# A change to a kernel

A Trainium2 kernel in raw Bass. Each change is traced through the code before it is run; then its result is given, and at the end why.

## The inputs

From the reference program:

~~~python
kernel_name = 'mk_audio_tower_d1_tok_audfeat2048_r4_dc79f2'
~~~

The reference program's inputs, by name, type and shape:

~~~text
x: float32 [32, 256, 512]
L0_tok_Wqkv: float32 [1536, 512]
L0_tok_b_qkv: float32 [1536]
L0_tok_Wout: float32 [512, 512]
L0_tok_b_out: float32 [512]
L0_attn_Wq: float32 [512, 512]
L0_attn_bq: float32 [512]
L0_attn_Wkv: float32 [512, 256]
L0_attn_bkv: float32 [256]
L0_attn_Wo: float32 [512, 512]
L0_attn_bo: float32 [512]
L0_ffn_router_w: float32 [8, 512]
L0_ffn_w1: float32 [8, 512, 256]
L0_ffn_w2: float32 [8, 512, 256]
L0_ffn_w3: float32 [8, 256, 512]
~~~

## The kernel

This version passes the check below. Parts that the changes do not touch are left out, as marked.

~~~python
import numpy as np
import concourse.bass as bass
from concourse import mybir
from contextlib import ExitStack
F32, F32R, BF16, U32 = mybir.dt.float32, mybir.dt.float32r, mybir.dt.bfloat16, mybir.dt.uint32
ACT, ALU, AX = mybir.ActivationFunctionType, mybir.AluOpType, mybir.AxisListType
P = 128
D = 512
KT = D // P
NH, HD = 16, 32
NG = 4
SEG = 64
T = 32 * P
NTILE = T // P
PAIR = 2 * P
NPAIR = NTILE // 2
SCALE = 1.0 / float(np.sqrt(HD))
EPS = 1e-5
NE = 8
NBLOCK = 2 * T // P + NE - 1
TAIL = (NBLOCK - 1) // 4 * 4
I32 = mybir.dt.int32
XROW = D + 2
W = KT * 3 * D
EXP12 = KT * D
EXP3 = 2 * D
EARLY = (0, 1, 2, 3, 7)
def dilated_attention(nc, x_pairs, wqkv, bqk, bv, wout, bout, bo_sb, h1_dram, h1b_dram, h1_stored, h1_out, next_h1, wa_parts, ident, early_loads, wb, wb_parts,
                      chunks, chunk_parts, halves_dram):
    ctx = ExitStack()
    with ctx:
        sb = lambda name, shape, dt=F32: ctx.enter_context(nc.sbuf_tensor("a_" + name, shape, dt))
        sem = lambda name: ctx.enter_context(nc.semaphore("a_" + name))
        bank = [ctx.enter_context(nc.psum_tensor(f"a_bank{i}", [P, 512], F32)) for i in range(8)]
# ... lines 35 to 66 left out
        v_full, v_taken = sem("v_full"), sem("v_taken")
# ... lines 68 to 74 left out
        h1b_done, h1b_stored = sem("h1b_done"), [sem(f"h1b_stored{a}") for a in range(2)]
        chunk_in, chunk_hi_done, chunk_lo_done, chunk_stored = sem("chunk_in"), sem("chunk_hi_done"), sem("chunk_lo_done"), sem("chunk_stored")
        cuts = [slice(0, PAIR), slice(PAIR, D), slice(D, 2 * D), slice(2 * D, 3 * D)]
        stage = [w_stage[:, :, c] for c in cuts] + [wo_stage[:, :, :]]
        his = [w_hi[:, :, c] for c in cuts] + [wo_hi[:, :, :]]
        los = [w_lo[:, :, c] for c in cuts] + [wo_lo[:, :, :]]
        block = ctx.enter_context(nc.Block())
        @block.sync
        def _(sp):
            sp.dma_start(x_raw[:], x_pairs[0, 0:1].rearrange("o p k t -> (o p) k t")).then_inc(x_in, 16)
            for c in range(4):
                sp.dma_start(stage[c], wqkv[:, :, cuts[c]]).then_inc(w_in[c], 16)
                if c == 0:
                    sp.dma_start(bqk_raw[:], bqk).then_inc(consts_in, 16)
                    sp.dma_start(bv_sb[:], bv).then_inc(consts_in, 16)
                    sp.dma_start(bout_sb[:], bout).then_inc(consts_in, 16)
            sp.dma_start(stage[4], wout).then_inc(w_in[4], 16)
            for dst, src in early_loads:
                sp.dma_start(dst, src).then_inc(early_in, 16)
            def store(p, a):
                sp.wait_ge(h1_done, 2 * p + a + 1)
                sp.dma_start(h1_dram[bass.ds((2 * p + a) * P, P), :], h1[a][:]).then_inc(h1_stored[a], 16)
            def store_b(p, a):
                sp.wait_ge(h1b_done, 2 * p + a + 1)
                sp.dma_start(h1b_dram[bass.ds((2 * p + a) * P, P), :], h1b[a][:]).then_inc(h1b_stored[a], 16)
            def load(p):
                sp.wait_ge(x_split, p)
                sp.dma_start(x_raw[:], x_pairs[0, bass.ds(p, 1)].rearrange("o p k t -> (o p) k t")).then_inc(x_in, 16)
            load(1)
            sp.wait_ge(w_split, 4)
            for c in range(3):
                sp.dma_start(wb_parts[c][0], wb[c]).then_inc(wb_in[c], 16)
            load(2)
            store(0, 0)
            store(0, 1)
            with sp.Fori(2, NPAIR - 1) as p:
                load(p + 1)
                store_b(p - 2, 0)
                store_b(p - 2, 1)
                store(p - 1, 0)
                store(p - 1, 1)
            for a in range(2):
                sp.wait_ge(h1_stored[a], 16 * (NPAIR - 2))
            sp.dma_start(next_h1, h1_dram[0:P, :]).then_inc(next_h1_in, 16)
            for p in (NPAIR - 2, NPAIR - 1):
                store_b(p - 1, 0)
                store_b(p - 1, 1)
                store(p, 0)
                store(p, 1)
            store_b(NPAIR - 1, 0)
            store_b(NPAIR - 1, 1)
            sp.wait_ge(next_h1_in, 16)
            sp.wait_ge(early_in, 16 * len(early_loads))
            sp.wait_ge(wb_in[2], 16)
            for a in range(2):
                sp.wait_ge(h1_stored[a], 16 * NPAIR)
                sp.wait_ge(h1b_stored[a], 16 * NPAIR)
        @block.gpsimd
        def _(pool):
            pool.memset(k_blk[:], 0.0).then_inc(zeroed, 1)
            def split(p):
                pool.wait_ge(x_in, 16 * (p + 1))
                pool.sem_inc(pool_held, 1)
                pool.tensor_copy(x_hi[:], x_raw[:]).then_inc(x_hi_done, 1)
                pool.wait_ge(x_hi_done, p + 1)
                pool.tensor_tensor(x_lo[:], x_raw[:], x_hi[:].bitcast(F32), ALU.subtract).then_inc(x_split, 1)
            def add_bo(p):
                for a in range(2):
                    pool.wait_ge(h1_done, 2 * p + a + 1)
                    if not isinstance(p, int) or p > 0:
                        pool.wait_ge(h1b_stored[a], 16 * p)
                    pool.sem_inc(pool_held, 1)
                    pool.tensor_tensor(h1b[a][:], h1[a][:], bo_sb[:], ALU.add).then_inc(h1b_done, 1)
            def load_chunk(c):
                pool.dma_start(chunk_raw, chunks[bass.ds(c, 1)].rearrange("o p n -> (o p) n")).then_inc(chunk_in, 16)
            def split_chunk(c, more):
                pool.wait_ge(chunk_in, 16 * (c + 1))
                if not isinstance(c, int) or c > 0:
                    pool.wait_ge(chunk_stored, 2 * 16 * c)
                pool.sem_inc(pool_held, 1)
                pool.tensor_copy(chunk_hi, chunk_raw).then_inc(chunk_hi_done, 1)
                pool.wait_ge(chunk_hi_done, c + 1)
                pool.tensor_tensor(chunk_lo, chunk_raw, chunk_hi.bitcast(F32), ALU.subtract).then_inc(chunk_lo_done, 1)
                pool.wait_ge(chunk_lo_done, c + 1)
                pool.sem_inc(pool_held, 1)
                for half, src in enumerate((chunk_hi, chunk_lo)):
                    pool.dma_start(halves_dram[half, bass.ds(c, 1)].rearrange("o p n -> (o p) n"), src.bitcast(F32)).then_inc(chunk_stored, 16)
                if more:
                    load_chunk(c + 1)
            pool.wait_ge(v_full, 2)
            split(1)
            pool.wait_ge(w_split, 4)
            load_chunk(0)
            pool.wait_ge(early_in, 16 * len(early_loads))
            with pool.Fori(2, NPAIR) as p:
                pool.wait_ge(v_full, 2 * p)
                split(p)
                add_bo(p - 2)
                for k in range(2):
                    split_chunk(2 * (p - 2) + k, True)
            for c in range(2):
                raw, hi, lo = wb_parts[c]
                pool.wait_ge(wb_in[c], 16)
                pool.tensor_copy(hi, raw).then_inc(wb_hi_done, 1)
                pool.wait_ge(wb_hi_done, c + 1)
                pool.tensor_tensor(lo, raw, hi.bitcast(F32), ALU.subtract).then_inc(wb_split, 1)
            add_bo(NPAIR - 2)
            for c in range(2 * (NPAIR - 2), NTILE):
                split_chunk(c, c < NTILE - 1)
            add_bo(NPAIR - 1)
            pool.wait_ge(chunk_stored, 2 * 16 * NTILE)
        @block.scalar
        def _(act):
            for c in range(5):
                act.wait_ge(w_in[c], 16)
                nc.scalar.copy(his[c], stage[c]).then_inc(w_hi_done, 1)
            act.wait_ge(scaled_bias, 1)
            act.wait_ge(zeroed, 3)
            def take_qk(p):
                for i in range(2):
                    act.wait_ge(qk_full, 4 * p + i + 1)
                    for ft in (2 * i, 2 * i + 1):
                        last = nc.scalar.activation(q_T[:, ft, :], bank[i][:, (ft % 2) * PAIR:(ft % 2 + 1) * PAIR],
                                                    ACT.Identity, bias=bqk_sb[:, ft:ft + 1], scale=SCALE)
                    last.then_inc(q_taken, 1)
                for i in range(2):
                    act.wait_ge(qk_full, 4 * p + i + 3)
                    for ft in (2 * i, 2 * i + 1):
                        for h in range(4):
                            r = slice(HD * h, HD * h + HD)
                            src = bank[2 + i][r, (ft % 2) * PAIR:(ft % 2 + 1) * PAIR]
                            last = nc.scalar.activation(k_blk[r, :, ft, h % 2, :], src.rearrange("p (s k) -> p s k", s=4),
                                                        ACT.Identity, bias=bqk_sb[r, 4 + ft:5 + ft])
                    last.then_inc(k_taken, 1)
            def exps(p, a, i):
                act.wait_ge(max_done, 4 * p + 2 * a + i + 1)
                for h in range(8 * i, 8 * i + 8):
                    last = nc.scalar.activation(probs[a][:, h, :], bank[2 * a + i][:, (h % 8) * SEG:(h % 8 + 1) * SEG],
                                                ACT.Exp, bias=neg_max[a][:, h:h + 1], accum_out=sums[a][:, h:h + 1])
                last.then_inc(exp_done, 1)
            def y_high(p, a):
                act.wait_ge(pv_full, 2 * p + a + 1)
                nc.scalar.copy(y_hi[a][:].rearrange("p k t -> p (k t)"), bank[5][:]).then_inc(y_hi_done, 1)
            def iteration(p, new, old):
                if new:
                    take_qk(p)
                if old:
                    y_high(p - 1, 0)
                if new:
                    exps(p, 0, 0)
                if old:
                    y_high(p - 1, 1)
                if new:
                    exps(p, 0, 1)
                    exps(p, 1, 0)
                    exps(p, 1, 1)
            iteration(0, True, False)
            with act.Fori(1, NPAIR) as p:
                iteration(p, True, True)
            iteration(NPAIR, False, True)
# ... lines 235 to 289 left out
            def iteration(p, new, old, first_old=False):
                if old:
                    scale_probs(p - 1, 0)
                    take_probs_T(p - 1, 0)
                    scale_probs(p - 1, 1)
                if new:
                    take_v(p, 0, old)
                if old:
                    y_low(p - 1, 0)
                    take_probs_T(p - 1, 1)
                if new:
                    maxima(p, 0)
                    maxima(p, 1)
                if new:
                    take_v(p, 1, old)
                if old:
                    y_low(p - 1, 1)
                if old:
                    take_out(p - 1, 0, first_old)
                    take_out(p - 1, 1, first_old)
# ... lines 310 to 387 left out
            def iteration(p, new, old, first_old=False):
                if new:
                    project_qk(p, not old)
                if old:
                    transpose_probs(p - 1, 0, first_old)
                if new:
                    project_v(p, 0, not old)
                if old:
                    weigh_values(p - 1, 0)
                if new:
                    project_v(p, 1, not old)
                if old:
                    transpose_probs(p - 1, 1, first_old)
                if new:
                    scores(p, 0)
                    scores(p, 1)
                if old:
                    weigh_values(p - 1, 1)
                    project_out(p - 1, 0, new)
                    project_out(p - 1, 1, new)
# ... lines 408 to 413 left out
def causal_attention(nc, h1_dram, h1b_dram, h1, h1_stored, wb_parts, small, h2_dram, xn_dram, logits, next_small):
    ctx = ExitStack()
    with ctx:
        sb = lambda name, shape, dt=F32: ctx.enter_context(nc.sbuf_tensor("b_" + name, shape, dt))
        sem = lambda name: ctx.enter_context(nc.semaphore("b_" + name))
        bank = [ctx.enter_context(nc.psum_tensor(f"b_bank{i}", [P, 512], F32)) for i in range(8)]
        (_, wq_hi, wq_lo), (_, wkv_hi, wkv_lo), (wo_stage, _, _) = wb_parts
        wo_hi, wo_lo = sb("wo_hi", [P, KT, D], F32R), sb("wo_lo", [P, KT, D], F32R)
        ident, mask_f, cos_sb, sin_sb, bq_sb, bk_sb, bv_sb, router_sb = (small[n] for n in ("ident", "mask", "cos", "sin", "bq", "bk", "bv_col", "router"))
# ... lines 423 to 456 left out
        y_done, y_hi_done, y_lo_done, wo_full = sem("y_done"), sem("y_hi_done"), sem("y_lo_done"), sem("wo_full")
        h2_done, h2_stored, xn2_stored = sem("h2_done"), sem("h2_stored"), sem("xn2_stored")
        xn2_T_full, xn2_T_taken = sem("xn2_T_full"), sem("xn2_T_taken")
        logits_full, logits_taken = sem("logits_full"), sem("logits_taken")
        dve_held, pool_held = sem("dve_held"), sem("pool_held")
        known = lambda t: isinstance(t, int)
        block = ctx.enter_context(nc.Block())
        @block.sync
        def _(sp):
            def load_h1(t):
                sp.wait_ge(xn1_done, t)
                sp.dma_start(h1, h1_dram[bass.ds(t * P, P), :]).then_inc(h1_in, 16)
            def load_residual(t):
                if not known(t) or t > 0:
                    sp.wait_ge(h2_done, t)
                sp.dma_start(resid[:], h1b_dram[bass.ds(t * P, P), :]).then_inc(resid_in, 16)
            def store_h2(t):
                sp.wait_ge(h2_done, t + 1)
                sp.dma_start(h2_dram[bass.ds(t * P, P), :], h2[:]).then_inc(h2_stored, 16)
            def store_xn2(t):
                sp.wait_ge(xn2_done, t + 1)
                sp.dma_start(xn_dram[bass.ds(t * P, P), 0:D], xn2[:]).then_inc(xn2_stored, 16)
            for a in range(2):
                sp.wait_ge(h1_stored[a], 16 * NPAIR)
            load_h1(1)
            load_residual(0)
            for dst, src in next_small:
                sp.dma_start(dst, src).then_inc(small_in, 16)
            load_h1(2)
            load_h1(3)
            def iteration(t, more_h1):
                store_h2(t - 2)
                load_residual(t - 1)
                if more_h1:
                    load_h1(t + 2)
                store_xn2(t - 2)
            with sp.Fori(2, NTILE - 2) as t:
                iteration(t, True)
            for t in range(NTILE - 2, NTILE + 1):
                iteration(t, False)
            store_h2(NTILE - 1)
            store_xn2(NTILE - 1)
            sp.wait_ge(h2_stored, 16 * NTILE)
            sp.wait_ge(xn2_stored, 16 * NTILE)
            sp.wait_ge(small_in, 16 * len(next_small))
            sp.wait_ge(resid_in, 16 * NTILE)
        @block.gpsimd
        def _(pool):
            pool.memset(minus_half[:], -0.5).then_inc(zeroed, 1)
            pool.wait_ge(zeroed, 1)
            def rstd(t, var, out, var_done, done):
                pool.wait_ge(var_done, t + 1)
                pool.tensor_tensor(out[:], var[:], minus_half[:], ALU.pow).then_inc(done, 1)
            def rotate(t):
                pool.wait_ge(k_taken, t + 1)
                half = HD // 2
                for a, b in ((0, half), (half, 0)):
                    last = pool.tensor_tensor(rope_s[:, :, a:a + half], qk[:, :, b:b + half],
                                              sin_sb[:, a:a + half].unsqueeze(1).to_broadcast([P, NH + NG, half]), ALU.mult)
                last.then_inc(sin_done, 1)
            def spread_recip(t):
                pool.wait_ge(recip_done, t + 1)
                pool.sem_inc(pool_held, 1)
                pool.tensor_copy(recip_d[:].rearrange("p j g d -> p g j d"),
                                 recip[:].rearrange("p (g j) -> p g j", j=4).unsqueeze(3).to_broadcast([P, NG, 4, HD])).then_inc(spread, 1)
            def move_v(t):
                pool.wait_ge(v_taken, t + 1)
                if not known(t) or t > 0:
                    pool.wait_ge(pv_full, t)
                pool.sem_inc(pool_held, 1)
                pool.tensor_copy(v[:], v_next[:]).then_inc(v_moved, 1)
            def iteration(i, new, mid, late, next_norm):
                if next_norm:
                    rstd(i + 1, var1, rstd1, var1_done, rstd1_done)
                if new:
                    rotate(i)
                if mid:
                    spread_recip(i - 1)
                if late:
                    rstd(i - 2, var2, rstd2, var2_done, rstd2_done)
                if new:
                    move_v(i)
            rstd(0, var1, rstd1, var1_done, rstd1_done)
            iteration(0, True, False, False, True)
            iteration(1, True, True, False, True)
            with pool.Fori(2, NTILE - 1) as i:
                iteration(i, True, True, True, True)
            iteration(NTILE - 1, True, True, True, False)
            iteration(NTILE, False, True, True, False)
            iteration(NTILE + 1, False, False, True, False)
# ... lines 547 to 553 left out
            def xT_high(t):
                act.wait_ge(xT_full, t + 1)
                nc.scalar.copy(xT_hi[:].rearrange("p k t -> p (k t)"), bank[4][:]).then_inc(xT_hi_done, 1)
# ... lines 557 to 578 left out
            def take_recip_T(t):
                act.wait_ge(rT_full, t + 1)
                nc.scalar.copy(recip_T[:], bank[4][:]).then_inc(rT_taken, 1)
# ... lines 582 to 584 left out
            def take_xn2_T(t):
                act.wait_ge(xn2_T_full, t + 1)
                nc.scalar.copy(xn2_T[:].rearrange("p k t -> p (k t)"), bank[7][:]).then_inc(xn2_T_taken, 1)
            def iteration(i, new, mid, routed, next_norm):
                if new:
                    take_v(i)
                if routed:
                    take_xn2_T(i - 3)
                if mid:
                    take_probs_T(i - 1)
                    take_recip_T(i - 1)
                if new:
                    take_qT_kT(i)
                if next_norm:
                    xT_high(i + 1)
                if mid:
                    y_high(i - 1)
                if new:
                    exps(i)
# ... lines 604 to 631 left out
            def norm_h1(t):
                norm(t, xn1, h1, mv1, rstd1, rstd1_done, xn1_done)
# ... lines 634 to 681 left out
            def iteration(i, new, mid, late, routed, next_norm):
                if new:
                    take_q(i)
                if next_norm:
                    stats_of_h1(i + 1)
                if new:
                    take_k(i)
                if mid:
                    reciprocals(i - 1)
                if next_norm:
                    norm_h1(i + 1)
                if new:
                    rope(i)
                if late:
                    residual_sum(i - 2)
                    stats_of_h2(i - 2)
                if routed:
                    take_logits(i - 3)
                if mid:
                    scale_y(i - 1)
                if next_norm:
                    xT_low(i + 1)
                if mid:
                    y_low(i - 1)
                if late:
                    norm_h2(i - 2)
                if new:
                    maxima(i)
# ... lines 710 to 734 left out
            def transpose_x(t):
                pe.wait_ge(xn1_done, t + 1)
                if not known(t) or t > 1:
                    pe.wait_ge(rT_taken, t - 1)
                elif t == 1:
                    pe.wait_ge(q_taken, 1)
                for kt in range(KT):
                    last = nc.tensor.transpose(bank[4][:, kt * P:(kt + 1) * P], xn1[:, kt * P:(kt + 1) * P], ident[:])
                last.then_inc(xT_full, 1)
# ... lines 744 to 825 left out
            def iteration(i, new, mid, late, routed, next_norm):
                if new:
                    project(i)
                if routed:
                    transpose_xn2(i - 3)
                if late:
                    project_out(i - 2)
                if routed:
                    route(i - 3, new)
                if mid:
                    transpose_probs(i - 1)
                    transpose_recip(i - 1, new)
                if new:
                    transpose_qk(i)
                if mid:
                    weigh_values(i - 1)
                if next_norm:
                    transpose_x(i + 1)
                if new:
                    scores(i)
# ... lines 846 to 856 left out
def routed_experts(nc, logits, in_row_buf, halves_dram, halves, w3, small, xn_dram, out_dram):
    ctx = ExitStack()
    with ctx:
        sb = lambda name, shape, dt=F32: ctx.enter_context(nc.sbuf_tensor("d_" + name, shape, dt, side="right"))
        rb = lambda name, shape, dt=F32: ctx.enter_context(nc.sbuf_tensor("c_" + name, shape, dt))
        sem = lambda name: ctx.enter_context(nc.semaphore("d_" + name))
        bank = [ctx.enter_context(nc.psum_tensor(f"d_bank{i}", [P, 512], F32)) for i in range(8)]
        ident, before, expert_m8, expert_low, rows_full, part_1, part_pad, assign_ik, col = (small[n] for n in NEXT_TABLES)
        before_16, ones = rb("before_16", [P, P], BF16), rb("ones", [P, P], BF16)
        zero = sb("zero", [P, D])
        TE = [P, NTILE, NE]
        top = [rb(f"top{k}", [P, NTILE]) for k in range(2)]
        hit, hit_m8 = rb("hit", TE), rb("hit_m8", TE)
        choice = rb("choice", [P, NTILE])
# ... lines 871 to 887 left out
        unused, token = rb("unused", [P, NBLOCK]), rb("token", [P, NBLOCK])
        index_f = rb("index_f", [P, 2, NBLOCK])
        index = sb("index", [P, 2, NBLOCK], U32)
        which = sb("which", [P, NBLOCK, 2])
        done_cmp, expert_f = rb("done_cmp", [1, NBLOCK, NE]), rb("expert_f", [1, NBLOCK])
        expert = sb("expert", [1, NBLOCK], U32)
        idx_in = [sb(f"idx_in{i}", [P, 1], U32) for i in range(4)]
        idx_out = [sb(f"idx_out{i}", [P, 1], U32) for i in range(2)]
        xg = [sb(f"xg{i}", [P, XROW]) for i in range(4)]
        wsel = [sb(f"wsel{i}", [P, 2]) for i in range(2)]
        wg = [sb(f"wg{i}", [P, 1]) for i in range(2)]
        xg_T_hi, xg_T_lo = sb("xg_T_hi", [P, KT, P], F32R), sb("xg_T_lo", [P, KT, P], F32R)
        gate = [sb(f"gate{i}", [P, PAIR]) for i in range(2)]
        hidden = [sb(f"hidden{i}", [P, PAIR]) for i in range(2)]
# ... lines 902 to 904 left out
        zeroed, pad_rows = sem("zeroed"), sem("pad_rows")
# ... lines 906 to 910 left out
        experts_known, parts_marked = sem("experts_known"), sem("parts_marked")
        ones_ready, blocks_marked, tiles_marked = sem("ones_ready"), sem("blocks_marked"), sem("tiles_marked")
        pool_held = sem("pool_held")
        idx_in_done, idx_out_done = sem("idx_in_done"), sem("idx_out_done")
        xg_in = [sem(f"xg_in{i}") for i in range(4)]
        wsel_done, wg_done = sem("wsel_done"), sem("wg_done")
        xg_T_full, xg_T_hi_done, xg_T_taken = sem("xg_T_full"), sem("xg_T_hi_done"), sem("xg_T_taken")
        up_full, gate_done, hidden_done = sem("up_full"), sem("gate_done"), sem("hidden_done")
        hidden_T_full, hidden_T_taken = sem("hidden_T_full"), sem("hidden_T_taken")
        down_full, y_done, added = sem("down_full"), sem("y_done"), sem("added")
        halves_flat = halves.rearrange("p s h n -> p (s h n)")
        A = 2 * NTILE
        CHUNKS = 4
        part = lambda c: slice(c * (A // CHUNKS), (c + 1) * (A // CHUNKS))
        block = ctx.enter_context(nc.Block())
        @block.sync
        def _(sp):
            sp.wait_ge(zeroed, 1)
            sp.dma_start(out_dram[T:T + P, :], zero[:]).then_inc(pad_rows, 16)
            sp.wait_ge(weights_ready, 1)
            sp.dma_start(xn_dram.rearrange("(i p) n -> p i n", p=P)[:, :, D:XROW], weights[:]).then_inc(weights_out, 16)
            for e in range(NE):
                sp.wait_ge(halves_in[e], 2 * 16)
                sp.sem_inc(experts_loaded, 1)
        @block.scalar
        def _(act):
            act.wait_ge(gap_ready, 1)
            nc.scalar.activation(exp_gap[:], gap[:], ACT.Exp).then_inc(exp_gap_done, 1)
            act.wait_ge(blocks_marked, 1)
            for c in range(CHUNKS):
                nc.scalar.activation(marks[:, part(c), 0], in_blk[:, part(c)], ACT.Copy, scale=part_1[:]).then_inc(parts_marked, 1)
            def take_x(b):
                act.wait_ge(xg_T_full, b + 1)
                nc.scalar.copy(xg_T_hi[:].rearrange("p k t -> p (k t)"), bank[0][:]).then_inc(xg_T_hi_done, 1)
            def gate_of(b, par):
                act.wait_ge(up_full, b + 1)
                nc.scalar.activation(gate[par][:], bank[2 + par][:, 0:PAIR], ACT.Silu).then_inc(gate_done, 1)
            def take_hidden(b):
                act.wait_ge(hidden_T_full, b + 1)
                nc.scalar.copy(hidden_T[:].rearrange("p k t -> p (k t)"), bank[4][:, 0:PAIR]).then_inc(hidden_T_taken, 1)
            def iteration(b, par, up, down, nxt):
                if down:
                    take_hidden(b - 1)
                if up:
                    gate_of(b, par)
                if nxt:
                    take_x(b + 1)
            take_x(0)
            iteration(0, 0, True, False, True)
            with act.Fori(0, TAIL // 2) as u:
                b = 2 * u + 1
                iteration(b, 1, True, True, True)
                iteration(b + 1, 0, True, True, True)
            for b in range(TAIL + 1, NBLOCK):
                iteration(b, b % 2, True, True, b < NBLOCK - 1)
            iteration(NBLOCK, NBLOCK % 2, False, True, False)
        @block.gpsimd
        def _(pool):
            def load_halves(e):
                for half in range(2):
                    pool.dma_start(halves[:, e, half].rearrange("p (k n) -> p k n", k=KT),
                                   halves_dram[half, e * KT:(e + 1) * KT].rearrange("k p n -> p k n")).then_inc(halves_in[e], 16)
            pool.memset(zero[:], 0.0).then_inc(zeroed, 1)
            pool.memset(ones[:], 1.0).then_inc(ones_ready, 1)
            pool.memset(chosen[:, NTILE], 0.0).then_inc(ones_ready, 1)
            pool.tensor_copy(before_16[:], before[:]).then_inc(ones_ready, 1)
            for e in EARLY:
                load_halves(e)
            pool.wait_ge(blocks_marked, 1)
            for c in range(CHUNKS):
                pool.tensor_tensor(marks[:, part(c), 1], in_blk[:, part(c)], assign_ik[:, part(c)].unsqueeze(2).to_broadcast([P, A // CHUNKS, NBLOCK]), ALU.mult).then_inc(tiles_marked, 1)
            pool.wait_ge(routed, 1)
            pool.wait_ge(weights_out, 16)
            pool.wait_ge(pad_rows, 16)
            def gather(b, slot):
                pool.tensor_copy(idx_in[slot][:], index[:, 0, bass.ds(b, 1)]).then_inc(idx_in_done, 1)
                pool.wait_ge(idx_in_done, b + 1)
                pool.sem_inc(pool_held, 1)
                pool.indirect_dma_start(xg[slot][:], None, xn_dram, bass.IndirectOffsetOnAxis(idx_in[slot][:, 0:1], 0)).then_inc(xg_in[slot], 16)
            def scatter(b, par):
                pool.tensor_copy(idx_out[par][:], index[:, 1, bass.ds(b, 1)]).then_inc(idx_out_done, 1)
                pool.wait_ge(idx_out_done, b + 1)
                pool.wait_ge(y_done, b + 1)
                if not isinstance(b, int) or b > 0:
                    pool.wait_ge(added, 16 * b)
                pool.sem_inc(pool_held, 1)
                pool.indirect_dma_start(out_dram, bass.IndirectOffsetOnAxis(idx_out[par][:, 0:1], 0), y[par][:], None,
                                        compute_op=ALU.add).then_inc(added, 16)
            for b in range(4):
                gather(b, b)
            pool.wait_ge(experts_known, 1)
            for e in sorted(set(range(NE)) - set(EARLY)):
                load_halves(e)
            def four(u):
                for k in range(4):
                    scatter(4 * u + k, k % 2)
                    gather(4 * u + k + 4, k)
            four(0)
            with pool.Fori(1, TAIL // 4 - 1) as u:
                four(u)
            for b in range(TAIL - 4, NBLOCK):
                scatter(b, b % 2)
                if b + 4 < NBLOCK:
                    gather(b + 4, b % 4)
            pool.wait_ge(added, 16 * NBLOCK)
        @block.vector
        def _(dve):
            steps = [0]
            def step(instruction):
                steps[0] += 1
                instruction.then_inc(route, 1)
                dve.wait_ge(route, steps[0])
            V = nc.vector
# ... lines 1024 to 1035 left out
            V.tensor_tensor(gap[:], top[1][:], top[0][:], ALU.subtract).then_inc(gap_ready, 1)
            V.tensor_tensor(chosen[:, 0:NTILE], onehot[:, :, 0], onehot[:, :, 1], ALU.add).then_inc(chosen_ready, 1)
            dve.wait_ge(exp_gap_done, 1)
            step(V.tensor_scalar(denom[:], exp_gap[:], 1.0, None, ALU.add))
            step(V.reciprocal(weights[:, :, 0], denom[:]))
            V.tensor_tensor(weights[:, :, 1], weights[:, :, 0], exp_gap[:], ALU.mult).then_inc(weights_ready, 1)
            dve.wait_ge(ranked, 1)
            ranks = bank[0][:, 0:(NTILE + 1) * NE].rearrange("p (i e) -> p i e", e=NE)
# ... lines 1044 to 1055 left out
            step(V.tensor_copy(row_f[:], row_i[:]))
            V.tensor_tensor(in_blk[:], blk_f[:].unsqueeze(2).to_broadcast([P, A, NBLOCK]), col[:, 0:NBLOCK].unsqueeze(1).to_broadcast([P, A, NBLOCK]), ALU.is_equal).then_inc(blocks_marked, 1)
            for c in range(CHUNKS):
                V.tensor_tensor(in_row[:, part(c)], row_f[:, part(c)].unsqueeze(2).to_broadcast([P, A // CHUNKS, P]),
                                col[:].unsqueeze(1).to_broadcast([P, A // CHUNKS, P]), ALU.is_equal).then_inc(marks_ready, 1)
            dve.wait_ge(list_full, 1)
            step(V.tensor_copy(listed[:].rearrange("p a b -> p (a b)"), bank[5][:, 0:2 * NBLOCK]))
# ... lines 1063 to 1065 left out
            step(V.scalar_tensor_tensor(token[:], tile_f[:], float(P), listed[:, 0], ALU.mult, ALU.add))
            step(V.tensor_scalar(token[:], token[:], -1.0, None, ALU.add))
            V.tensor_scalar(index_f[:, 0], token[:], 0.0, None, ALU.max)
            step(V.scalar_tensor_tensor(which[:, :, 1], tile_f[:], -2.0, listed[:, 1], ALU.mult, ALU.add))
            V.tensor_scalar(which[:, :, 0], which[:, :, 1], -1.0, 1.0, ALU.mult, ALU.add)
            step(V.tensor_scalar(unused[:], listed[:, 0], 0.0, None, ALU.is_equal))
            step(V.scalar_tensor_tensor(index_f[:, 1], unused[:], part_pad[:], token[:], ALU.mult, ALU.add))
            V.tensor_copy(index[:], index_f[:]).then_inc(routed, 1)
            step(V.tensor_tensor(done_cmp[:], last_b[0:1, :].unsqueeze(1).to_broadcast([1, NBLOCK, NE]), col[0:1, 0:NBLOCK].unsqueeze(2).to_broadcast([1, NBLOCK, NE]), ALU.is_le))
            step(V.tensor_reduce(expert_f[:], done_cmp[:], AX.X, ALU.add))
            step(V.tensor_scalar(expert_f[:], expert_f[:], float(NE - 1), None, ALU.min))
            V.tensor_copy(expert[:], expert_f[:]).then_inc(experts_known, 1)
            def x_low(b):
                dve.wait_ge(xg_T_hi_done, b + 1)
                V.tensor_tensor(xg_T_lo[:].rearrange("p k t -> p (k t)"), bank[0][:], xg_T_hi[:].rearrange("p k t -> p (k t)").bitcast(F32), ALU.subtract).then_inc(xg_T_taken, 1)
            def hidden_of(b, par):
                dve.wait_ge(gate_done, b + 1)
                V.tensor_tensor(hidden[par][:], gate[par][:], bank[2 + par][:, PAIR:2 * PAIR], ALU.mult).then_inc(hidden_done, 1)
            def weigh(b, par, slot):
                dve.wait_ge(xg_in[slot], 4 * (b - slot) + 16)
                V.tensor_tensor(wsel[par][:], xg[slot][:, D:XROW], which[:, bass.ds(b, 1), :].rearrange("p b k -> p (b k)"), ALU.mult).then_inc(wsel_done, 1)
                dve.wait_ge(wsel_done, b + 1)
                V.tensor_reduce(wg[par][:], wsel[par][:], AX.X, ALU.add).then_inc(wg_done, 1)
                dve.wait_ge(wg_done, b + 1)
                dve.wait_ge(down_full, b + 1)
                if not isinstance(b, int) or b > 1:
                    dve.wait_ge(added, 16 * (b - 1))
                V.tensor_scalar(y[par][:], bank[6 + par][:], wg[par][:], None, ALU.mult).then_inc(y_done, 1)
            def iteration(b, k, up, down, nxt):
                if up:
                    hidden_of(b, k % 2)
                if nxt:
                    x_low(b + 1)
                if down:
                    weigh(b - 1, (k + 1) % 2, (k + 3) % 4)
# ... lines 1101 to 1110 left out
        def _(pe):
# ... lines 1112 to 1120 left out
                pe.wait_ge(tiles_marked, c + 1)
                pe.wait_ge(parts_marked, c + 1)
                for a in range(*part(c).indices(A)):
                    last = nc.tensor.matmul(bank[5][:, 0:2 * NBLOCK], in_row[:, a], marks[:, a].rearrange("p c b -> p (c b)"), start=a == 0, stop=a == A - 1)
            last.then_inc(list_full, 1)
            pe.wait_ge(routed, 1)
            pe.wait_ge(experts_known, 1)
            def transpose_x(b, slot):
                pe.wait_ge(xg_in[slot], 4 * (b - slot) + 16)
                if not isinstance(b, int) or b > 0:
                    pe.wait_ge(xg_T_taken, b)
                for kt in range(KT):
                    last = nc.tensor.transpose(bank[0][:, kt * P:(kt + 1) * P], xg[slot][:, kt * P:(kt + 1) * P], ident[:])
                last.then_inc(xg_T_full, 1)
            def expert_of(b):
                return pe.value_load(expert[0:1, bass.ds(b, 1)], min_val=0, max_val=NE - 1)
            def up(b, par, e):
                pe.wait_ge(experts_loaded, e + 1)
                pe.wait_ge(xg_T_taken, b + 1)
# ... lines 1140 to 1147 left out
                last.then_inc(up_full, 1)
            def transpose_hidden(b, par):
                pe.wait_ge(hidden_done, b + 1)
                for ft in range(2):
                    last = nc.tensor.transpose(bank[4][:, ft * P:(ft + 1) * P], hidden[par][:, ft * P:(ft + 1) * P], ident[:])
                last.then_inc(hidden_T_full, 1)
            def down(b, par, e):
                pe.wait_ge(hidden_T_taken, b + 1)
                if not isinstance(b, int) or b > 1:
                    pe.wait_ge(y_done, b - 1)
                for ft in range(2):
                    last = nc.tensor.matmul(bank[6 + par][:], hidden_T[:, ft], w3[:, bass.ds(e * EXP3 + ft * D, D)], start=ft == 0, stop=ft == 1)
                last.then_inc(down_full, 1)
            def iteration(b, k, is_up, is_down, nxt, e_before=None):
                e = expert_of(b) if is_up else None
                if is_down:
                    transpose_hidden(b - 1, (k + 1) % 2)
                if is_up:
                    up(b, k % 2, e)
                if nxt:
                    transpose_x(b + 1, (k + 1) % 4)
                if is_down:
                    down(b - 1, (k + 1) % 2, e_before)
                return e
# ... lines 1172 to 1183 left out
def shape_constants():
    f = lambda a: np.ascontiguousarray(a, dtype=np.float32)
    p = np.arange(P)
    inv_freq = (1.0 / 10000.0 ** (np.arange(0, HD, 2, dtype=np.float32) / np.float32(HD))).astype(np.float32)
    angles = np.arange(P, dtype=np.float32)[:, None] * inv_freq
    sin, cos = np.sin(angles), np.cos(angles)
    e = np.arange(NE)
    rows = lambda a: f(np.broadcast_to(a, (P,) + a.shape))
    return {
        "ident": f(np.eye(P)),
        "mask": f(np.where(p[None, :] <= p[:, None], 0.0, -1e30)),
        "cos": f(np.concatenate([cos, cos], axis=1)),
        "sin": f(np.concatenate([-sin, sin], axis=1)),
        "before": f(p[:, None] < p[None, :]),
        "expert_m8": rows(e - 8.0),
        "expert_low": rows((e[None, :] < e[:, None]).astype(np.float32)),
        "rows_full": rows(np.arange(NTILE) * float(P)),
        "part_1": f(p[:, None] + 1),
        "part_pad": f(p[:, None] + T + 1),
        "assign_ik": rows(np.arange(2 * NTILE) * 1.0),
        "col": rows(p * 1.0),
    }
SMALL = {"ident": [P, P], "mask": [P, P], "cos": [P, HD], "sin": [P, HD], "bq": [P, D], "bk": [P, P], "bv_col": [P, 1], "bo": [P, D], "router": [P, KT, NE]}
TABLES = {"before": [P, P], "expert_m8": [P, NE], "expert_low": [P, NE, NE], "rows_full": [P, NTILE], "part_1": [P, 1], "part_pad": [P, 1],
          "assign_ik": [P, 2 * NTILE], "col": [P, P]}
NEXT_TABLES = ("ident",) + tuple(TABLES)
def build(nc, a, out):
    h1_dram = nc.dram_tensor("h1_dram", (T, D), F32).ap()
    h1b_dram = nc.dram_tensor("h1b_dram", (T, D), F32).ap()
    xn_dram = nc.dram_tensor("xn_dram", (T, XROW), F32).ap()
    with ExitStack() as ctx:
        base = (nc.sbuf_base + 31) // 32 * 32
        arena = ctx.enter_context(nc.sbuf_tensor("weights_arena", [P, 4 * W], F32))
        small = {n: ctx.enter_context(nc.sbuf_tensor("small_" + n, shape, F32, side="right")) for n, shape in {"ident": [P, P], **TABLES}.items()}
        over_arena = lambda name, at, n: nc.alloc_sbuf_tensor_at(name, [P, KT, n], F32R, offset=base + 4 * at)
        in_arena = lambda at, n: arena[:, at:at + KT * n].rearrange("p (k n) -> p k n", k=KT)
        raw, split = 2 * W, 3 * W
        wb_parts = [
            (in_arena(raw, D), over_arena("wq_hi", split, D)[:], over_arena("wq_lo", split + KT * D, D)[:]),
            (in_arena(raw + KT * D, PAIR), over_arena("wkv_hi", split + 2 * KT * D, PAIR)[:], over_arena("wkv_lo", split + 2 * KT * D + KT * PAIR, PAIR)[:]),
            (in_arena(raw + KT * (D + PAIR), D), None, None),
        ]
        wa_parts = (in_arena(raw, 3 * D), over_arena("wqkv_hi", 0, 3 * D)[:], over_arena("wqkv_lo", W, 3 * D)[:])
        spare = raw + KT * (2 * D + PAIR)
        assert spare + 2 * D <= 3 * W
        chunk_parts = (arena[:, spare:spare + D], nc.alloc_sbuf_tensor_at("chunk_hi", [P, D], F32R, offset=base + 4 * (spare + D))[:])
        halves_dram = nc.dram_tensor("halves_dram", (2, NTILE, P, D), F32).ap()
        w3 = arena[:, 0:NE * EXP3]
        halves = nc.alloc_sbuf_tensor_at("halves", [P, NE, 2, EXP12], F32R, offset=base + 4 * NE * EXP3)[:]
        assert NE * EXP3 + 3 * D <= 2 * W and NE * (EXP3 + 2 * EXP12) * 4 <= nc.sbuf_usable_end - base
        loads = lambda names: [(small[n][:], a[n]) for n in names]
        attention_ctx = ExitStack()
        small.update({n: attention_ctx.enter_context(nc.sbuf_tensor("small_" + n, shape, F32)) for n, shape in SMALL.items() if n != "ident"})
        h1_out = [attention_ctx.enter_context(nc.sbuf_tensor(f"h1_out{i}", [P, D], F32)) for i in range(2)]
        next_h1 = attention_ctx.enter_context(nc.sbuf_tensor("next_h1", [P, D], F32))[:]
        h1_stored = [ctx.enter_context(nc.semaphore(f"h1_stored{i}")) for i in range(2)]
        with nc.sbuf_tensor("chunk_lo", [P, D], F32R) as chunk_lo:
            dilated_attention(nc, a["x_pairs"], a["wqkv"], a["bqk"], a["bv"], a["wout"], a["bout"], small["bo"], h1_dram, h1b_dram, h1_stored, h1_out, next_h1,
                              wa_parts, small["ident"], loads(SMALL), (a["wq"], a["wkv"], a["wo"]), wb_parts, a["w12"], chunk_parts + (chunk_lo[:],), halves_dram)
        logits = ctx.enter_context(nc.sbuf_tensor("logits", [P, NTILE * NE], F32, side="right"))
        causal_attention(nc, h1_dram, h1b_dram, next_h1, h1_stored, wb_parts, small, out, xn_dram, logits,
                         loads(TABLES) + [(w3.rearrange("p (e n) -> p e n", e=NE), a["w3"].rearrange("e p n -> p e n"))])
        attention_ctx.close()
        in_row_buf = ctx.enter_context(nc.sbuf_tensor("in_row_buf", [P, T], F32, side="right"))
        routed_experts(nc, logits, in_row_buf, halves_dram, halves, w3, small, xn_dram, out)
# ... lines 1249 to 1277 left out
def kernel(**inputs):
    import concourse.bacc as bacc
    from concourse.bass_utils import run_bass_kernel_spmd
    nc = bacc.Bacc("TRN2", target_bir_lowering=False, num_devices=1)
    arrays = {**laid_out(**inputs), **shape_constants()}
    aps = {n: nc.dram_tensor(n, a.shape, mybir.dt.from_np(a.dtype), kind="ExternalInput").ap() for n, a in arrays.items()}
    out = nc.dram_tensor("out", (T + P, D), F32, kind="ExternalOutput").ap()
    build(nc, aps, out)
    r = run_bass_kernel_spmd(nc, [arrays], core_ids=[0])
    return r.results[0]["out"][:T].reshape(NTILE, P, D)
~~~

## The check

Each version is built for the chip and then run in the instruction-level simulator with its race detector on. The run must end, and the outputs must be finite and agree with the reference within bounds. A version can fail by a data race, a semaphore race, a deadlock, NaN or inf, wrong values, a read of memory that it has not written, or a refusal by the build. The simulator fills memory that was never written with NaN and refuses most reads of bytes that still belong to an earlier tile.

## Change 1, to the kernel above

~~~diff
--- before.py
+++ after.py
@@ -78,7 +78,7 @@
         stage = [w_stage[:, :, c] for c in cuts] + [wo_stage[:, :, :]]
         his = [w_hi[:, :, c] for c in cuts] + [wo_hi[:, :, :]]
         los = [w_lo[:, :, c] for c in cuts] + [wo_lo[:, :, :]]
-        block = ctx.enter_context(nc.Block())
+        block = ctx.enter_context(nc.Block(no_gpsimd_drain=True))
         @block.sync
         def _(sp):
             sp.dma_start(x_raw[:], x_pairs[0, 0:1].rearrange("o p k t -> (o p) k t")).then_inc(x_in, 16)
@@ -166,21 +166,25 @@
             pool.wait_ge(w_split, 4)
             load_chunk(0)
             pool.wait_ge(early_in, 16 * len(early_loads))
-            with pool.Fori(2, NPAIR) as p:
-                pool.wait_ge(v_full, 2 * p)
-                split(p)
-                add_bo(p - 2)
-                for k in range(2):
-                    split_chunk(2 * (p - 2) + k, True)
             for c in range(2):
                 raw, hi, lo = wb_parts[c]
                 pool.wait_ge(wb_in[c], 16)
                 pool.tensor_copy(hi, raw).then_inc(wb_hi_done, 1)
                 pool.wait_ge(wb_hi_done, c + 1)
                 pool.tensor_tensor(lo, raw, hi.bitcast(F32), ALU.subtract).then_inc(wb_split, 1)
+            def prepare(p, first_chunk, count):
+                pool.wait_ge(v_full, 2 * p)
+                split(p)
+                add_bo(p - 2)
+                for k in range(count):
+                    split_chunk(first_chunk + k, True)
+            for p in range(2, 6):
+                prepare(p, 3 * (p - 2), 3)
+            with pool.Fori(6, NPAIR - 1) as p:
+                prepare(p, 2 * p, 2)
+            prepare(NPAIR - 1, 2 * (NPAIR - 1), 1)
             add_bo(NPAIR - 2)
-            for c in range(2 * (NPAIR - 2), NTILE):
-                split_chunk(c, c < NTILE - 1)
+            split_chunk(NTILE - 1, False)
             add_bo(NPAIR - 1)
             pool.wait_ge(chunk_stored, 2 * 16 * NTILE)
         @block.scalar
@@ -460,7 +464,7 @@
         logits_full, logits_taken = sem("logits_full"), sem("logits_taken")
         dve_held, pool_held = sem("dve_held"), sem("pool_held")
         known = lambda t: isinstance(t, int)
-        block = ctx.enter_context(nc.Block())
+        block = ctx.enter_context(nc.Block(no_gpsimd_drain=True))
         @block.sync
         def _(sp):
             def load_h1(t):
@@ -861,7 +865,7 @@
         rb = lambda name, shape, dt=F32: ctx.enter_context(nc.sbuf_tensor("c_" + name, shape, dt))
         sem = lambda name: ctx.enter_context(nc.semaphore("d_" + name))
         bank = [ctx.enter_context(nc.psum_tensor(f"d_bank{i}", [P, 512], F32)) for i in range(8)]
-        ident, before, expert_m8, expert_low, rows_full, part_1, part_pad, assign_ik, col = (small[n] for n in NEXT_TABLES)
+        ident, before, expert_m8, expert_low, rows_full, part_1, part_pad, assign_ik, col, others_all = (small[n] for n in NEXT_TABLES)
         before_16, ones = rb("before_16", [P, P], BF16), rb("ones", [P, P], BF16)
         zero = sb("zero", [P, D])
         TE = [P, NTILE, NE]
@@ -891,6 +895,7 @@
         which = sb("which", [P, NBLOCK, 2])
         done_cmp, expert_f = rb("done_cmp", [1, NBLOCK, NE]), rb("expert_f", [1, NBLOCK])
         expert = sb("expert", [1, NBLOCK], U32)
+        same, others = rb("same", [1, NBLOCK]), sb("others", [1, NBLOCK], U32)
         idx_in = [sb(f"idx_in{i}", [P, 1], U32) for i in range(4)]
         idx_out = [sb(f"idx_out{i}", [P, 1], U32) for i in range(2)]
         xg = [sb(f"xg{i}", [P, XROW]) for i in range(4)]
@@ -917,12 +922,12 @@
         xg_T_full, xg_T_hi_done, xg_T_taken = sem("xg_T_full"), sem("xg_T_hi_done"), sem("xg_T_taken")
         up_full, gate_done, hidden_done = sem("up_full"), sem("gate_done"), sem("hidden_done")
         hidden_T_full, hidden_T_taken = sem("hidden_T_full"), sem("hidden_T_taken")
-        down_full, y_done, added = sem("down_full"), sem("y_done"), sem("added")
+        down_full, y_done, added = sem("down_full"), sem("y_done"), [sem(f"added{i}") for i in range(2)]
         halves_flat = halves.rearrange("p s h n -> p (s h n)")
         A = 2 * NTILE
         CHUNKS = 4
         part = lambda c: slice(c * (A // CHUNKS), (c + 1) * (A // CHUNKS))
-        block = ctx.enter_context(nc.Block())
+        block = ctx.enter_context(nc.Block(no_gpsimd_drain=True))
         @block.sync
         def _(sp):
             sp.wait_ge(zeroed, 1)
@@ -987,32 +992,37 @@
                 pool.wait_ge(idx_in_done, b + 1)
                 pool.sem_inc(pool_held, 1)
                 pool.indirect_dma_start(xg[slot][:], None, xn_dram, bass.IndirectOffsetOnAxis(idx_in[slot][:, 0:1], 0)).then_inc(xg_in[slot], 16)
-            def scatter(b, par):
+            def scatter(b, par, rolled=False):
                 pool.tensor_copy(idx_out[par][:], index[:, 1, bass.ds(b, 1)]).then_inc(idx_out_done, 1)
                 pool.wait_ge(idx_out_done, b + 1)
                 pool.wait_ge(y_done, b + 1)
-                if not isinstance(b, int) or b > 0:
-                    pool.wait_ge(added, 16 * b)
+                if rolled:
+                    pool.wait_ge(added[par], 8 * (b - par))
+                    pool.wait_ge(added[1 - par], pool.value_load(others[0:1, bass.ds(b, 1)], min_val=16, max_val=8 * NBLOCK + 8))
+                elif b > 0:
+                    pool.wait_ge(added[par], 16 * (b // 2))
+                    pool.wait_ge(added[1 - par], 16 * ((b + 1) // 2))
                 pool.sem_inc(pool_held, 1)
                 pool.indirect_dma_start(out_dram, bass.IndirectOffsetOnAxis(idx_out[par][:, 0:1], 0), y[par][:], None,
-                                        compute_op=ALU.add).then_inc(added, 16)
+                                        compute_op=ALU.add).then_inc(added[par], 16)
             for b in range(4):
                 gather(b, b)
-            pool.wait_ge(experts_known, 1)
+            pool.wait_ge(experts_known, 2)
             for e in sorted(set(range(NE)) - set(EARLY)):
                 load_halves(e)
-            def four(u):
+            def four(u, rolled):
                 for k in range(4):
-                    scatter(4 * u + k, k % 2)
+                    scatter(4 * u + k, k % 2, rolled)
                     gather(4 * u + k + 4, k)
-            four(0)
+            four(0, False)
             with pool.Fori(1, TAIL // 4 - 1) as u:
-                four(u)
+                four(u, True)
             for b in range(TAIL - 4, NBLOCK):
-                scatter(b, b % 2)
+                scatter(b, b % 2, True)
                 if b + 4 < NBLOCK:
                     gather(b + 4, b % 4)
-            pool.wait_ge(added, 16 * NBLOCK)
+            for par in range(2):
+                pool.wait_ge(added[par], 16 * ((NBLOCK + 1 - par) // 2))
         @block.vector
         def _(dve):
             steps = [0]
@@ -1074,6 +1084,8 @@
             step(V.tensor_tensor(done_cmp[:], last_b[0:1, :].unsqueeze(1).to_broadcast([1, NBLOCK, NE]), col[0:1, 0:NBLOCK].unsqueeze(2).to_broadcast([1, NBLOCK, NE]), ALU.is_le))
             step(V.tensor_reduce(expert_f[:], done_cmp[:], AX.X, ALU.add))
             step(V.tensor_scalar(expert_f[:], expert_f[:], float(NE - 1), None, ALU.min))
+            step(V.tensor_tensor(same[:, 1:], expert_f[:, 1:], expert_f[:, :NBLOCK - 1], ALU.is_equal))
+            V.scalar_tensor_tensor(others[:, 1:], same[:, 1:], -16.0, others_all[0:1, 1:], ALU.mult, ALU.add).then_inc(experts_known, 1)
             V.tensor_copy(expert[:], expert_f[:]).then_inc(experts_known, 1)
             def x_low(b):
                 dve.wait_ge(xg_T_hi_done, b + 1)
@@ -1089,7 +1101,7 @@
                 dve.wait_ge(wg_done, b + 1)
                 dve.wait_ge(down_full, b + 1)
                 if not isinstance(b, int) or b > 1:
-                    dve.wait_ge(added, 16 * (b - 1))
+                    dve.wait_ge(added[par], 8 * (b - par))
                 V.tensor_scalar(y[par][:], bank[6 + par][:], wg[par][:], None, ALU.mult).then_inc(y_done, 1)
             def iteration(b, k, up, down, nxt):
                 if up:
@@ -1124,7 +1136,7 @@
                     last = nc.tensor.matmul(bank[5][:, 0:2 * NBLOCK], in_row[:, a], marks[:, a].rearrange("p c b -> p (c b)"), start=a == 0, stop=a == A - 1)
             last.then_inc(list_full, 1)
             pe.wait_ge(routed, 1)
-            pe.wait_ge(experts_known, 1)
+            pe.wait_ge(experts_known, 2)
             def transpose_x(b, slot):
                 pe.wait_ge(xg_in[slot], 4 * (b - slot) + 16)
                 if not isinstance(b, int) or b > 0:
@@ -1202,10 +1214,11 @@
         "part_pad": f(p[:, None] + T + 1),
         "assign_ik": rows(np.arange(2 * NTILE) * 1.0),
         "col": rows(p * 1.0),
+        "others_all": rows(16.0 * ((np.arange(NBLOCK) + 1) // 2)),
     }
 SMALL = {"ident": [P, P], "mask": [P, P], "cos": [P, HD], "sin": [P, HD], "bq": [P, D], "bk": [P, P], "bv_col": [P, 1], "bo": [P, D], "router": [P, KT, NE]}
 TABLES = {"before": [P, P], "expert_m8": [P, NE], "expert_low": [P, NE, NE], "rows_full": [P, NTILE], "part_1": [P, 1], "part_pad": [P, 1],
-          "assign_ik": [P, 2 * NTILE], "col": [P, P]}
+          "assign_ik": [P, 2 * NTILE], "col": [P, P], "others_all": [P, NBLOCK]}
 NEXT_TABLES = ("ident",) + tuple(TABLES)
 def build(nc, a, out):
     h1_dram = nc.dram_tensor("h1_dram", (T, D), F32).ap()
~~~

### Trace

1. The hunks, in order.
- Dilated attention: the Block gets `no_gpsimd_drain=True`.
- Its Pool stream: the `wb_parts` split moves before the loop. Chunks are spread by `prepare` as 3 each for p=2..5, 2 each for p=6..14, 1 for p=15, then chunk 31.
- Causal attention: Block flag.
- Experts: tables unpack gains `others_all`. New tiles are `same` (`rb`, [1,71] F32) and `others` (`sb`, [1,71] U32). `added` becomes two semaphores, and the Block flag is set.
- `scatter`: per-parity waits, one of them from `pool.value_load(others...)`. `experts_known` is awaited at 2.
- DVE: `same` and `others` are computed, and `weigh` waits on `added[par]`. PE waits for 2. The constants gain `others_all`.

2. Does any block lose an order that the Pool drain supplied? In attention A, Pool ends on `pool.wait_ge(chunk_stored, 2 * 16 * NTILE)`. The `h1b` adds are awaited by Sync through `h1b_done`. The early `wb_split` writes precede many chunk splits whose completions are awaited, and each Q7 core processes its shares in order. In B, `rstd`, `spread` and `v_moved` results have consumers, some in lines left out. In the experts block, Pool's DMAs are awaited through `halves_in`, `xg_in` and `added`. Nothing printed depends on the drain; the Trainium skill does not say what the builder flag does.

3. Chunk arithmetic. With NPAIR=16, p=2..5 gives first chunks 0, 3, 6, 9, covering 0..11. p=6 gives 12,13; p=10 gives 20,21; p=14 gives 28,29. p=15 gives 30, then 31 with `more=False`. Each `split_chunk` with `more` true loads c+1 exactly once, after `pool.wait_ge(chunk_lo_done, c + 1)`. `chunk_stored` ends at 32*32=1024, as awaited. The totals agree.

4. Can the early `wb` split deadlock or overwrite live bytes? Sync issues the `wb` loads after `load(1)` (needs x_split 1) and `w_split` 4. Pool waits for the same `w_split` 4 after `split(1)`, so `wb_in[c]` arrives without needing Pool again. The outputs lie at 3W..4W. The phase-A weights use 0..W, W..2W and raw 2W..3W, and `spare+2D` = 2W+5120+1024 = 3W exactly. No overlap is printed.

5. Does `add_bo` still progress? At p=3, `add_bo(1)` needs `h1b_stored` 16, from Sync's `store_b(0)` in its iteration p=2, after `load(3)`, which needs x_split 3. Pool's `split(2)` precedes `add_bo(0)` and `split(3)` precedes `add_bo(1)`. This relation is the old one for every p, including p=14 (`add_bo(12)`) and the tail `add_bo(14)`. No cycle.

6. New tables. NEXT_TABLES has `ident` plus nine names, matching ten names unpacked. `others_all` is allocated through TABLES and loaded through `loads(TABLES)`, awaited by `small_in`. Growth is about 284 bytes each on the right side for `others_all` and `others`, and for `same` on the left; the total cannot be formed because allocations are left out.

7. `same` lies in the `c_` area, which late experts' `halves` may cover. Arena end is 98304 bytes past base, which is expert 4's start (32768+4*16384). Experts 4,5,6 load only after `pool.wait_ge(experts_known, 2)`. The `others` instruction that reads `same` makes one of those two increments, and the `expert` copy makes the other. That closes it.

8. Operand legality. `scalar_tensor_tensor` reads two SBUF inputs at partition 0 and writes U32. Values are small whole numbers. `same` is separated from its reader by `step`. Entry 0 of `others` is unwritten, but rolled scatters begin at b=4. Range: b=4 gives 32 or 16; b=70 gives 560 or 544. Limits are 16 and 8*71+8=576.

9. Semaphore counts. For b=4, par 0: `added[0]` ≥ 32, two even scatters (0,2). `others[4]` is 32 (odd scatters 1,3), or 16 if block 4 has block 3's expert. For b=5: `added[1]` ≥ 32, `added[0]` ≥ 48 or 32. Final values are 16*36 and 16*35. Each parity has at most one scatter in flight, since `added[par]` is complete before a new one, so no wait can be met by mixed increments.

10. `y[par]` reuse: `dve.wait_ge(added[par], 8 * (b - par))` at b=6 waits 48, scatters 0,2,4 landed. Block 4's y is consumed. Closed.

11. `idx_out[par]` reuse. Is scatter b-2 finished when its index tile is rewritten? `pool.tensor_copy(idx_out[par][:], ...)` stands first in `scatter`, before `added[par]` is awaited. Formerly scatter b-1 had awaited `16 * (b-1)`, which includes b-2. Take blocks 4, 5, 6 of one expert. Scatter 4 is issued from `idx_out[0]`. Scatter 5 awaits `added[1]` 32 and `added[0]` only 32, which covers 0 and 2 but not 4. Its `y_done` 6 implies y[1] was free, hence scatter 3, and not 4. `gather(9, 1)` follows, concerning `idx_in`. Then scatter 6 copies into `idx_out[0]` while scatter 4 need not have completed. The wait `added[0]` ≥ 48 comes after the copy. With 64 full blocks' worth of assignments over 8 experts, runs of equal expert are certain. If the indirect DMA's index read counts until completion, this is an unordered write over a read. If descriptor generation on Pool has consumed the indices first, only that reading saves it.

12. Destination rows. Within an expert, real tokens are distinct, so scatters b-1 and b of one expert touch different token rows. What of unused slots? There `listed` is 0, token is -1, and `part_pad` adds p+T+1, so the row is T+p, the same row for that partition in every block. `expert_f` is clipped by `ALU.min` to NE-1, so wholly unused blocks count as expert 7.

13. Are there such blocks? Assignments are 8192 = 64 blocks' worth, and NBLOCK=71 is the worst case. Eight roundings up add at most seven blocks, so uneven counts typically leave a few unused at the end. For blocks 69 and 70 both unused, `same[70]` is 1 and scatter 70 awaits `added[1]` ≥ 544, scatters up to 67. Scatter 69 may be in flight, and both accumulate into rows T..T+127. A partly filled last block of expert 7 followed by an unused block collides likewise. The Trainium skill states that an accumulating DMA beside another access of the same bytes needs the earlier one's semaphore. Those rows are dropped by `[:T]`, so values stay right, but the accesses are unordered.

14. Weighing. Deadlock, space and value paths closed where printed. Two unordered pairs remain: `idx_out[par]` rewritten before `added[par]`, met first at blocks of a run, and the pad-row accumulates of `out_dram` near the end. Both follow from `others` dropping 16 when the expert repeats. A pass would require the index read to be finished at issue and the pad-row overlap not to be counted. The forecast is a data race.

Verdict before the run: it fails with a data race (chance of passing: 35 in 100).

### Result

The version failed with a data race.

~~~text
RaceCondition: Single-core race (core 0)
WRITE(d_idx_out1) without proper synchronization with prior op READ(d_idx_out1) that updates d_added1 to 32, but this WRITE only waited on d_added1 >= 16.
Prior Instruction I-3489 :  PL DMACopy out=[dt.float32@out_set:[[512, 4224], [1, 512]]] in=[dt.float32@d_y1_set:[[512, 128], [1, 512]], dt.uint32@d_idx_out1_set:[[1, 128], [1, 1]], R[Pool_last_index_3487]] queue=qPoolDynamic mode=Copy oob_is_err=True cce_op=AluOpType.add single_packet=False ant_dge_precooked=False  update:S[d_added1]+=16
Current Instruction I-3549 :  PL TensorCopy out=[dt.uint32@d_idx_out1_set:[[1, 128], [1, 1]]] in=[dt.uint32@d_index_set:R[Pool_tmp_3554][[142, 128], [1, 1]]]  update:S[d_idx_out_done]++1
~~~

## Trying a fix

Step 11 found it: scatter 3 reads `d_idx_out1` and raises `d_added1` to 32; scatter 5's copy follows scatter 4's wait for only 16. The copy needs its own parity's wait first. Step 13's pad rows are mended too, by comparing experts before clipping.

~~~diff
--- before.py
+++ after.py
@@ -994,12 +994,12 @@
                 pool.indirect_dma_start(xg[slot][:], None, xn_dram, bass.IndirectOffsetOnAxis(idx_in[slot][:, 0:1], 0)).then_inc(xg_in[slot], 16)
             def scatter(b, par, rolled=False):
+                if rolled or b > 1:
+                    pool.wait_ge(added[par], 8 * (b - par))
                 pool.tensor_copy(idx_out[par][:], index[:, 1, bass.ds(b, 1)]).then_inc(idx_out_done, 1)
                 pool.wait_ge(idx_out_done, b + 1)
                 pool.wait_ge(y_done, b + 1)
                 if rolled:
-                    pool.wait_ge(added[par], 8 * (b - par))
                     pool.wait_ge(added[1 - par], pool.value_load(others[0:1, bass.ds(b, 1)], min_val=16, max_val=8 * NBLOCK + 8))
                 elif b > 0:
-                    pool.wait_ge(added[par], 16 * (b // 2))
                     pool.wait_ge(added[1 - par], 16 * ((b + 1) // 2))
                 pool.sem_inc(pool_held, 1)
@@ -1084,6 +1084,6 @@
             step(V.tensor_tensor(done_cmp[:], last_b[0:1, :].unsqueeze(1).to_broadcast([1, NBLOCK, NE]), col[0:1, 0:NBLOCK].unsqueeze(2).to_broadcast([1, NBLOCK, NE]), ALU.is_le))
             step(V.tensor_reduce(expert_f[:], done_cmp[:], AX.X, ALU.add))
+            step(V.scalar_tensor_tensor(same[:, 1:], expert_f[:, :NBLOCK - 1], float(NE - 1), expert_f[:, 1:], ALU.min, ALU.is_equal))
             step(V.tensor_scalar(expert_f[:], expert_f[:], float(NE - 1), None, ALU.min))
-            step(V.tensor_tensor(same[:, 1:], expert_f[:, 1:], expert_f[:, :NBLOCK - 1], ALU.is_equal))
             V.scalar_tensor_tensor(others[:, 1:], same[:, 1:], -16.0, others_all[0:1, 1:], ALU.mult, ALU.add).then_inc(experts_known, 1)
             V.tensor_copy(expert[:], expert_f[:]).then_inc(experts_known, 1)
~~~

Scatter 5 now waits for `added[1]` at 32 before its copy, so scatter 3's index read has ended. The awaited scatter was issued two blocks earlier, so no cycle arises. An unused block likely counts 8 before clipping and cannot equal a predecessor clipped to 7, so it keeps the full wait. No tile is added. A hidden fault in the overlapping `out_dram` accumulates or the register-valued waits remains the main risk. Chance of passing: 77 in 100.

The patched version passed the check.

The pass bears out the index rewrite as the reported fault, and the patch cures it; the patched version was not run on a chip. The scatter needed the moved wait anyway; only the early index copy is given up. The expert comparison, not tested alone, gives up the overlap of unused blocks. It rests on the left-out `last_b`, as "likely" concedes, and no run reported pad rows.

## Why change 1 failed

The checker's message sets the rule: an index tile counts as read until its DMA's increment, so a rewrite must be ordered after that increment, for instance by a wait for it or an explicit Pool drain in front of the rewrite. Before the change, `pool.wait_ge(added, 16 * b)` in each scatter after the first covered all earlier ones, so the next copy was safe. The Trainium skill says GPSIMD cores generate the descriptors of such a DMA; harm on a chip depends on when the indices are read and is unclear here.

The trace in hindsight. Step 11 decided it. Its example, scatter 6 over scatter 4 in `idx_out[0]`, is a later instance than the reported pair. The result settles its doubt for the checker only.

The pad-row accumulates of steps 12 and 13 were not reported. They are a separate hazard: nothing holds the bytes between an accumulate's read and its write, so an addition can be lost, here only in rows that `[:T]` drops. The patched version orders them if the left-out `last_b` gives unused blocks a count of 8. Whether this input has an unused block behind another unused block, or behind a partly filled block of expert 7, is not printed. Steps 2 and 6 leaned partly on left-out lines.

To carry over. When a wait on earlier DMAs is relaxed so that one more stays in flight, recount the reuse distance of every tile that those DMAs read or write, index tiles included, and check whether each tile's rewrite stands before or after the remaining wait.
